# A change to a kernel

A Trainium2 kernel in raw Bass. Each change is traced through the code before it is run; then its result is given, and at the end why.

## The inputs

From the reference program:

~~~python
kernel_name = 'mk_adj_resnorm_d2_adj_r2_21b5a4'
_drawn_inputs = setup_inputs
def setup_inputs(seed: int=0):
    np.random.seed(seed)
    _w = jnp.asarray
    def _rec_inputs():
        import jax
        import jax.numpy as jnp
        _gk = jax.random.key(seed)
        x = -0.0005207 + 1.001 * jax.random.normal(jax.random.fold_in(_gk, 1), (4096, 128), jnp.float32)
        _a = jax.random.bernoulli(jax.random.fold_in(_gk, 2), 0.00390625, (4096, 4096))
        _a = jnp.logical_or(_a, jnp.swapaxes(_a, -1, -2))
        _a = jnp.logical_or(_a, jnp.eye(4096, dtype=bool))
        adj = _a.astype(jnp.int32)
        return (x, adj)
    x, adj = _rec_inputs()
    def _L0_gnn_setup():
        import jax, jax.numpy as jnp
        import numpy as np
        N, IN_DIM, OUT_DIM = (4096, 128, 128)
        NEG_INF = -1000000000.0
        key = jax.random.key(seed)
        k1, k2, k3, k4 = jax.random.split(key, 4)
        X = jax.random.normal(k1, (N, IN_DIM), dtype=jnp.float32)
        A = jax.random.randint(k2, (N, N), 0, 2).astype(jnp.int32)
        W_fc = jax.random.normal(k3, (IN_DIM, OUT_DIM), dtype=jnp.float32) * (1.0 / np.sqrt(IN_DIM))
        b_fc = jnp.zeros((OUT_DIM,), dtype=jnp.float32)
        w_att = jax.random.normal(k4, (2 * OUT_DIM,), dtype=jnp.float32) * (1.0 / np.sqrt(2 * OUT_DIM))
        b_att = jnp.zeros((), dtype=jnp.float32)
        return {'X': X, 'A': A, 'W_fc': W_fc, 'b_fc': b_fc, 'w_att': w_att, 'b_att': b_att}
    _L0_gnn_all = _L0_gnn_setup()
    _L0_gnn_in = {k: v for k, v in _L0_gnn_all.items() if k in ('W_fc', 'b_fc', 'w_att', 'b_att')}
    del _L0_gnn_all
    def _L1_gnn_setup():
        import jax, jax.numpy as jnp
        import numpy as np
        N = 4096
        D = 128
        NEG_SLOPE = 0.01
        MASK_VAL = -1000000000000.0
        key = jax.random.key(seed)
        k1, k2, k3, k4 = jax.random.split(key, 4)
        x = jax.random.normal(k1, (N, D), dtype=jnp.float32)
        adj = jax.random.randint(k2, (N, N), 0, 2, dtype=jnp.int32)
        W = jax.random.normal(k3, (D, D), dtype=jnp.float32) * (1.0 / np.sqrt(D))
        a = jax.random.normal(k4, (2 * D, 1), dtype=jnp.float32) * (1.0 / np.sqrt(2 * D))
        return {'x': x, 'adj': adj, 'W': W, 'a': a}
    _L1_gnn_all = _L1_gnn_setup()
    _L1_gnn_in = {k: v for k, v in _L1_gnn_all.items() if k in ('W', 'a')}
    del _L1_gnn_all
    return {'x': x, 'adj': adj, 'L0_gnn_W_fc': _L0_gnn_in['W_fc'], 'L0_gnn_b_fc': _L0_gnn_in['b_fc'], 'L0_gnn_w_att': _L0_gnn_in['w_att'], 'L0_gnn_b_att': _L0_gnn_in['b_att'], 'L1_gnn_W': _L1_gnn_in['W'], 'L1_gnn_a': _L1_gnn_in['a']}
def setup_inputs(seed=0):
    import zlib
    import numpy as np
    out = dict(_drawn_inputs(seed))
    spreads = {'L0_gnn_b_fc': (0.0, 0.1)}
    factors = {}
    for name, (base, spread) in spreads.items():
        noise = np.random.default_rng([zlib.crc32(name.encode()), seed]).standard_normal(out[name].shape)
        drawn = base * np.exp(spread * noise) if base else spread * noise
        out[name] = jnp.asarray(drawn.astype(out[name].dtype))
    for name, factor in factors.items():
        out[name] = (out[name] * factor).astype(out[name].dtype)
    return out
~~~

## The kernel

This version passes the check below. Parts that the changes do not touch are left out, as marked.

~~~python
import math
from contextlib import ExitStack
import concourse.bass as bass
from concourse import mybir
F32 = mybir.dt.float32
BF16 = mybir.dt.bfloat16
FP8 = mybir.dt.float8e4
U8 = mybir.dt.uint8
U16 = mybir.dt.uint16
I32 = mybir.dt.int32
ALU = mybir.AluOpType
ACT = mybir.ActivationFunctionType
AX = mybir.AxisListType
P = 128
N = 4096
D = 128
TILES = N // P
PAIRS = TILES // 2
GROUP = 4
GROUPS = TILES // GROUP
BANK = 512
MASK_BYTE = 64
LIMIT = 30.0
# ... lines 24 to 31 left out
COLS = D + 3
QUARTERS = 4
QW = N // QUARTERS
STEPS = GROUPS * QUARTERS
PREPS = TILES // GROUP
NB, NB2 = 5, 3
PARTS = ((0, 3), (3, NB))
# ... lines 39 to 55 left out
def fast_path(nc, ident, flag, x_rows, adj_rows, out_rows, w_fc, b_fc, w_att, b_att, w_gat, a_gat):
    with ExitStack() as ctx:
        sem = lambda name: ctx.enter_context(nc.semaphore(name))
# ... lines 59 to 61 left out
        def sb(name, shape, dt):
            size = mybir.dt.size(dt)
            for n in shape[1:]:
                size *= n
            offset = top[0]
            top[0] += -(-size // 32) * 32
            return at(name, shape, dt, offset)
        banks = ctx.enter_context(nc.psum_tensor("banks", [P, 8, BANK], F32))
        store = sb("store", [P, TILES, N], U8)
        x_sb = sb("x_sb", [P, TILES, D], F32)
        feat_at = top[0]
        feat = sb("feat", [P, TILES, 2, D], F32R)
# ... lines 74 to 81 left out
        back = sb("back", [P, COLS], F32)
        sdq = sb("sdq", [P, TILES, 4], F32)
        sd1 = sb("sd1", [P, TILES, 3], F32)
        lsum = sb("lsum", [P, TILES], F32)
        w_out = sb("w_out", [P, D + 1], F32)
        held = sb("held", [P, TILES, 2], F32)
# ... lines 88 to 94 stand in the diff
        dots, m_sum = sb("dots", [P, GROUP, 2], F32), sb("m_sum", [P, GROUP, 2], F32)
        bad, bad1, warm = sb("bad", [P, 3], F32), sb("bad1", [P, 1], F32), sb("warm", [P, 1], F32)
        KB = 1024
# ... lines 98 to 113 left out
        def prep(tile, start, shape):
            n = 1
            for m in shape:
                n *= m
# ... lines 118 to 132 stand in the diff
        turned = banks[:, 0:4, :].rearrange("p b c -> p (b c)").bitcast(BF16).rearrange(
            "p (s t q l) -> p s t q l", s=2, t=GROUP, q=4)
        acc = banks[:, 4:6, :]
        def rows_of(first):
            return banks[:, first:first + 2, 0:2 * COLS].rearrange("p a (b c) -> p a b c", b=2)
# ... lines 138 to 153 stand in the diff
            "dots_ready", "shift1_ready", "normed", "x1_summed", "dots_out"))
        held_ready, low_ready, fac_ready, nlow_ready, bad_ready, bad_step = (sem(n) for n in (
            "held_ready", "low_ready", "fac_ready", "nlow_ready", "bad_ready", "bad_step"))
        bad_summed, flag_ready, spread, grown = (sem(n) for n in ("bad_summed", "flag_ready", "spread", "grown"))
        sums_act, sums_dve, feats_ready, late_feats_ready, excess_ready, weights_ready, used = (sem(n) for n in (
            "sums_act", "sums_dve", "feats_ready", "late_feats_ready", "excess_ready", "weights_ready", "used"))
        acc_done, projected, linv_ready, exp_ready, elu_ready, y_ready = (sem(n) for n in (
            "acc_done", "projected", "linv_ready", "exp_ready", "elu_ready", "y_ready"))
        chain, var_ready, var_step, rstd_ready, shift_ready, out_act, out_dve, out_done = (sem(n) for n in (
            "chain", "var_ready", "var_step", "rstd_ready", "shift_ready", "out_act", "out_dve", "out_done"))
        def rows(g):
            return slice(GROUP * g, GROUP * (g + 1))
        def masks(k, n):
            g, q = k // QUARTERS, 4 * (k % QUARTERS) + n
# ... lines 168 to 173 stand in the diff
            return slice(0, GROUP * EARLY) if n == 0 else slice(GROUP * EARLY, TILES)
        def sums_of(g):
            return grow_a[:, g * BANK:(g + 1) * BANK] if g < NB else grow_b[:, (g - NB) * BANK:(g - NB + 1) * BANK]
        def acc_of(g):
            return banks[:, BANK_OF[g], :]
# ... lines 179 to 182 left out
        def slots(g):
            return banks[:, 2 * slot(g):2 * slot(g) + 2, :].rearrange("p a (b c) -> p (a b) c", b=2)
        def positive(g):
            return pos_tiles[0 if g < NB else g - NB + 1].rearrange("p (t f) -> p t f", f=D)
        block = ctx.enter_context(nc.Block())
# ... lines 188 to 193 stand in the diff
            for i, (k, t, s, freed) in enumerate(plan):
                if freed:
                    sp.wait_ge(converted, freed)
                g, c = k // QUARTERS, k % QUARTERS
                sp.dma_start(landing(i), adj_rows[2 * g + t // 2, t % 2, :, c * QW:(c + 1) * QW]
                             ).then_inc(adj_landed[s], 16)
            for g in range(GROUPS):
                sp.wait_ge(out_dve, g + 1)
                if g >= NB:
                    sp.wait_ge(out_act, g - NB + 1)
                sp.dma_start(out_rows[:, 2 * g:2 * g + 2, :],
                             y[:, rows(g), :].rearrange("p (q b) f -> p q (b f)", b=2)).then_inc(out_done, 16)
            sp.wait_ge(out_done, 16 * GROUPS)
        @block.gpsimd
        def _(pool):
            nc.gpsimd.memset(ident[:, :], 0.0).then_inc(pool_step, 1)
            pool.wait_ge(pool_step, 1)
            nc.gpsimd.affine_select(out=ident[:, :], in_=ident[:, :], compare_op=ALU.not_equal, fill=1.0,
                                    base=0, pattern=[[-1, P]], channel_multiplier=1).then_inc(ident_ready, 1)
            pool.wait_ge(ident_ready, 1)
            nc.gpsimd.tensor_copy(ident16[:, :], ident[:, :]).then_inc(ident16_ready, 1)
            nc.gpsimd.memset(ones, 1.0).then_inc(consts_ready, 1)
            nc.gpsimd.memset(eps[:, :], EPS).then_inc(consts_ready, 1)
# ... lines 217 to 226 stand in the diff
                nc.gpsimd.tensor_tensor(var1[:, :], mv1[:, :, 1], eps[:, :], ALU.add).then_inc(pool_root, 1)
                pool.wait_ge(pool_root, 3 * g + 1)
                nc.gpsimd.tensor_tensor(rstd1[:, :], var1[:, :], minus_half[:, :], ALU.pow).then_inc(rstd1_ready, 1)
            def finish_dots(g):
                nc.gpsimd.tensor_tensor(m_sum[:, :, :], mv1[:, :, 0:1].to_broadcast([P, GROUP, 2]),
                                        a_sum[:, :].rearrange("p (o c) -> p o c", o=1).to_broadcast([P, GROUP, 2]),
                                        ALU.mult).then_inc(pool_root, 1)
# ... lines 234 to 239 left out
                nc.gpsimd.tensor_tensor(sd1[:, rows(g), 0:2], m_sum[:, :, :],
                                        rstd1[:, :].rearrange("p (t o) -> p t o", o=1).to_broadcast([P, GROUP, 2]),
                                        ALU.mult).then_inc(dots_out, 1)
            def root(g):
                pool.wait_ge(var_ready, g + 1)
                nc.gpsimd.tensor_tensor(var[:, rows(g)], mv[:, rows(g), 1], eps[:, :], ALU.add).then_inc(var_step, 1)
# ... lines 246 to 261 left out
            pool.wait_ge(back_ready, 1)
# ... lines 263 to 267 left out
            pool.wait_ge(converted, len(plan))
# ... lines 269 to 276 left out
            for g in range(NB + 1, GROUPS - 1):
                residual(g)
            for g in range(NB, GROUPS):
# ... lines 280 to 290 stand in the diff
                act.wait_ge(x_turned, p + 1)
                if p >= 2:
                    act.wait_ge(h_ready, p - 1)
                nc.scalar.copy(xT[p % 2], acc[:, 1 - p % 2, :]).then_inc(xT_ready, 1)
            def exp_logits(p):
# ... lines 296 to 308 stand in the diff
                nc.scalar.copy(store[:, rows(g), c * QW:(c + 1) * QW].bitcast(U16),
# ... lines 310 to 315 stand in the diff
            def take_sums(g):
                act.wait_ge(ring_used, 4 * QUARTERS * (g + 1))
                if g >= 1:
                    act.wait_ge(fin_ready, g)
                nc.scalar.copy(sums[:, :], acc[:, g % 2, :]).then_inc(sums_out, 1)
            def norm1(g):
                act.wait_ge(shift1_ready, g + 1)
                act.wait_ge(rstd1_ready, g + 1)
                for n in range(GROUP):
                    last = nc.scalar.activation(x_sb[:, GROUP * g + n, :], y1[:, n, :], ACT.Identity,
                                                bias=shift1[:, n:n + 1], scale=rstd1[:, n:n + 1])
                last.then_inc(normed, 1)
# ... lines 328 to 331 left out
            def grow_out(g):
                act.wait_ge(spread, g + 1)
                act.wait_ge(ring_used, 4 * (29 if g < 4 else 30 if g < NB else STEPS))
                nc.scalar.activation(sums_of(g), spread_at(g), ACT.Exp, scale=0.99).then_inc(grown, 1)
            def sums_off(share):
                for g in range(NB * share, GROUPS if share else NB, 2):
                    act.wait_ge(acc_done, g + 1)
                    nc.scalar.copy(sums_of(g), acc_of(g)).then_inc(sums_act, 1)
            def features(j, u):
                nc.scalar.activation(feats[:, u, 0:D - 1], x_sb[:, bass.ds(j, 1), 0:D - 1].rearrange("p o f -> p (o f)"),
                                     ACT.Identity, bias=nlow[:, bass.ds(j, 1)], scale=low[:, bass.ds(j, 1)])
                nc.scalar.copy(feats[:, u, D - 1:D], low[:, bass.ds(j, 1)]).then_inc(feats_ready, 1)
# ... lines 344 to 346 left out
            def excess_part(j, u, c):
                first, end = PARTS[c]
# ... lines 349 to 355 left out
            def second_share(j):
                if j == 0:
                    act.wait_ge(grown, GROUPS)
# ... lines 359 to 363 left out
            def elu_parts(g):
# ... lines 365 to 370 left out
                for n in range(GROUP):
                    last = nc.scalar.activation(positive(g)[:, n, :], slots(g)[:, n, 0:D], ACT.Relu,
# ... lines 373 to 380 stand in the diff
                if p + 2 < PREPS:
                    turn_out(p + 2)
# ... lines 383 to 428 stand in the diff
            act.wait_ge(low_ready, 2)
            act.wait_ge(fac_ready, 2)
# ... lines 431 to 450 left out
        def _(dve):
            steps = [0]
            def link(ins):
                steps[0] += 1
                ins.then_inc(prep_step, 1)
                dve.wait_ge(prep_step, steps[0])
            def convert(i):
                s = plan[i][2]
                dve.wait_ge(adj_landed[s], 16 * (1 + sum(p[2] == s for p in plan[:i])))
                if i >= 6:
                    dve.wait_ge(mask_turned, i - 5)
                nc.vector.tensor_scalar(mask8[:, i % 6, :], landing(i), 0.0, float(MASK_BYTE), ALU.is_gt, ALU.mult
# ... lines 463 to 489 stand in the diff
            def take_weights():
                last_row, total = h_ps[:, 0, 0, 0:D + 2], h_ps[:, 0, 1, 0:4]
                dve.wait_ge(w_made, 1)
                nc.vector.tensor_tensor(w_out[:, 0:D], w1[:, 0:D], last_row[:, 0:D], ALU.subtract)
                nc.vector.tensor_copy(w_out[:, D:D + 1], ident[:, P - 1:P])
                nc.vector.tensor_copy(a_sum[:, :], total[:, 0:2])
                nc.vector.tensor_copy(back[:, 0:D - 1], ident[:, 0:D - 1])
                nc.vector.tensor_scalar(back[:, D - 1:D], ident[:, P - 1:P], -1.0, None, ALU.add)
# ... lines 498 to 513 stand in the diff
                                        .to_broadcast([P, 2, 2, 4]), ALU.add)
                dve.wait_ge(e_held, p + 1)
                nc.vector.tensor_tensor(gv[:, :, :, 0:D - 1], hp[:, :, :, 0:D - 1],
# ... lines 517 to 522 stand in the diff
            def f_link(ins, g, n):
                ins.then_inc(fin_step, 1)
                dve.wait_ge(fin_step, 3 * g + n)
            def sums_in(g):
                dve.wait_ge(fin_ready, g + 1)
                gl = lsum[:, rows(g)]
# ... lines 529 to 537 left out
                for n in range(GROUP):
                    last = nc.vector.scalar_tensor_tensor(out=y1[:, n, :], in0=h_ps[:, n // 2, n % 2, 0:D],
# ... lines 540 to 552 left out
            def shifts1(g):
                dve.wait_ge(rstd1_ready, g + 1)
                dve.wait_ge(var1_ready, g + 1)
                nc.vector.scalar_tensor_tensor(out=shift1[:, :], in0=mv1[:, :, 0], scalar=-1.0, in1=rstd1[:, :],
                                               op0=ALU.mult, op1=ALU.mult).then_inc(shift1_ready, 1)
            def total(g):
                dve.wait_ge(normed, g + 1)
                nc.vector.tensor_reduce(sd1[:, rows(g), 2], x_sb[:, rows(g), :], AX.X, ALU.add).then_inc(x1_summed, 1)
# ... lines 561 to 564 left out
            def shift_features(n):
                dve.wait_ge(low_ready, n + 1)
                dve.wait_ge(x1_summed, EARLY if n == 0 else GROUPS)
                nc.vector.scalar_tensor_tensor(out=nlow[:, batch(n)], in0=low[:, batch(n)], scalar=-1.0 / D,
                                               in1=sd1[:, batch(n), 2], op0=ALU.mult, op1=ALU.mult).then_inc(nlow_ready, 1)
            def find_bad():
                nc.vector.tensor_reduce(bad[:, 0:1], sdq[:, :, 0:2], AX.XY, ALU.max, apply_absolute_value=True)
                nc.vector.tensor_reduce(bad[:, 1:2], sd1[:, :, 0:2], AX.XY, ALU.max, apply_absolute_value=True)
                nc.vector.tensor_reduce(bad[:, 2:3], lsum[:, :], AX.X, ALU.min).then_inc(bad_step, 1)
# ... lines 574 to 577 left out
                nc.vector.tensor_reduce(bad1[:, :], bad[:, :], AX.X, ALU.add).then_inc(bad_ready, 1)
# ... lines 579 to 588 left out
            def mask_part(q, u, c):
                mask_in(q, u, ring[u][c], *PARTS[c], NC * (2 * q + u) + c + 1)
# ... lines 591 to 601 left out
            def invert(g):
                dve.wait_ge(projected, g + 1)
                chained(nc.vector.tensor_scalar(linv[:, rows(g)], slots(g)[:, :, D], TINY, None, ALU.max))
                nc.vector.reciprocal(linv[:, rows(g)], linv[:, rows(g)]).then_inc(linv_ready, 1)
            def elu(g):
                dve.wait_ge(exp_ready, g + 1)
                nc.vector.scalar_tensor_tensor(out=y[:, rows(g), :], in0=y[:, rows(g), :], scalar=1.0,
                                               in1=positive(g), op0=ALU.min, op1=ALU.add).then_inc(elu_ready, 1)
# ... lines 610 to 621 left out
            def norm(g):
                dve.wait_ge(rstd_ready, g + 1)
                nc.vector.scalar_tensor_tensor(out=shift[:, rows(g)], in0=mv[:, rows(g), 0], scalar=-1.0,
                                               in1=rstd[:, rows(g)], op0=ALU.mult, op1=ALU.mult).then_inc(shift_ready, 1)
                dve.wait_ge(shift_ready, g + 1)
                for t in range(GROUP * g + (0 if g < NB else GROUP // 2), GROUP * (g + 1)):
                    last = nc.vector.tensor_scalar(y[:, t, :], y[:, t, :], rstd[:, t:t + 1], shift[:, t:t + 1],
                                                   ALU.mult, ALU.add)
                last.then_inc(out_dve, 1)
# ... lines 631 to 656 stand in the diff
                    sums_in(g - 1)
                if s == 2 and g >= 1:
# ... lines 659 to 661 left out
                if s == 0 and g >= 2:
                    total(g - 2)
                if k == STEPS - 4:
# ... lines 665 to 691 stand in the diff
            for q in range(PAIRS):
                second_share(q, 0)
# ... lines 694 to 722 left out
        def _(pe):
# ... lines 724 to 739 left out
            def turn_masks(i):
                k, t, _, _ = plan[i]
                if i == 0:
                    pe.wait_ge(dconst_ready, 1)
                if t == 0 and k >= 2:
                    pe.wait_ge(stored, k - 1)
                pe.wait_ge(converted, i + 1)
                rows_ = mask8[:, i % 6, :].bitcast(BF16)
                for m in range(4):
                    last = nc.tensor.transpose(turned[:, k % 2, t, m, :], rows_[:, m * P:(m + 1) * P], ident16[:, :])
                last.then_inc(mask_turned, 1)
            def aggregate(k, n):
                g, c = k // QUARTERS, k % QUARTERS
                q = 4 * c + n
                if c == 0 and n == 0 and g >= 2:
# ... lines 755 to 761 stand in the diff
                                                ring1[:, n, b * GROUP * P:(b + 1) * GROUP * P],
                                                start=(q == 0 and b == 0 and part == 0),
                                                stop=(q == PAIRS - 1 and b == 1 and part == 1))
                last.then_inc(ring_used, 1)
            def rows_back(g):
                if g == 0:
                    pe.wait_ge(back_ready, 1)
                else:
                    pe.wait_ge(fin_read, g)
                if g == GROUPS - 1:
                    pe.wait_ge(grown, NB)
# ... lines 773 to 777 left out
            def spread_sources(g):
                pe.wait_ge(held_ready, 1 if g < EARLY else 2)
                if g == 0:
                    pe.wait_ge(sums_out, GROUPS - 1)
                elif g < 3:
                    pe.wait_ge(fin_read, GROUPS - 1)
                elif g < NB:
                    pe.wait_ge(grown, g - 2)
                elif g == NB:
                    pe.wait_ge(sums_out, GROUPS)
                    pe.wait_ge(fin_read, GROUPS)
                to = spread_at(g)
                for n in range(GROUP):
                    last = nc.tensor.transpose(to[:, n * P:(n + 1) * P],
                                               held[:, g * GROUP + n, 0:1].to_broadcast([P, P]), ident[:, :])
                last.then_inc(spread, 1)
            def weighted(j, u, c, last=False):
                pe.wait_ge(weights_ready, NC * j + c + 1)
                first, end = PARTS[c]
                for g in range(first, end):
                    at_ = (g - first) * BANK
                    ins = nc.tensor.matmul(acc_of(g), feats[:, u, :], ring[u][c][:, at_:at_ + BANK],
                                           start=isinstance(j, int) and j == 0, stop=last)
                    if last:
                        ins.then_inc(acc_done, 1)
                if not last:
                    ins.then_inc(used, 1)
            def first_share(j, u, last=False):
                pe.wait_ge(feats_ready, j + 1)
                for c in range(NC):
                    weighted(j, u, c, last)
            def second_share(j):
                pe.wait_ge(late_feats_ready, j + 1)
                pe.wait_ge(weights_ready, NC * TILES + j + 1)
                if j == 0:
                    pe.wait_ge(grown, GROUPS)
# ... lines 814 to 822 left out
            def project(g):
# ... lines 824 to 831 left out
                elif g >= 2:
                    pe.wait_ge(exp_ready, g - 1)
                for n in range(GROUP):
                    last = nc.tensor.matmul(slots(g)[:, n, 0:D + 1], sums_of(g)[:, n * P:(n + 1) * P], w_out[:, :],
# ... lines 836 to 848 stand in the diff
            for p in range(PREPS):
# ... lines 850 to 858 stand in the diff
            nc.tensor.matmul(h_ps[:, 0, 1, 0:4], ones, w1[:, D:D + 4], start=True, stop=True).then_inc(w_made, 1)
            for k in range(1, STEPS):
                g, s = (k - 1) // QUARTERS, (k - 1) % QUARTERS
                for i in half(k, 0):
                    turn_masks(i)
                if k < STEPS - 1:
                    for i in half(k, 1):
                        turn_masks(i)
                if k == STEPS - 2:
# ... lines 868 to 889 stand in the diff
            rows_back(GROUPS - 1)
            weighted(1, 1, 1)
# ... lines 892 to 912 left out
def general_layer(nc, ident, flag, x, x_sb, h_sb, adj, out, w, bias, att_row, b_att, masked, leaky):
    tag = f"general{int(leaky)}_"
    with ExitStack() as ctx:
        sb = lambda name, shape, dt: ctx.enter_context(nc.sbuf_tensor(name, shape, dt))
        sem = lambda name: ctx.enter_context(nc.semaphore(name))
        w_sb, bias_sb, b_att_sb = sb(tag + "w", [P, D], F32), sb(tag + "bias", [P, D], F32), sb(tag + "b_att", [P, 1], F32)
# ... lines 919 to 924 left out
        neg_max, total, linv = sb(tag + "neg_max", [P, 1], F32), sb(tag + "total", [P, 1], F32), sb(tag + "linv", [P, 1], F32)
        weightsT = sb(tag + "wT", [P, 2, GROUP * P], F32)
# ... lines 927 to 931 left out
        (landed, xt_ready, xt_turned, xT_ready, h_done, sd_ready, row_made, row_ready, adj_landed, adj_read,
         max_ready, exp_done, turned, turned_out, summed, low_ready, low_exp, var_ready, std_ready, tile_done, out_done,
         one, two, consts_ready) = (sem(tag + n) for n in (
# ... lines 935 to 938 left out
        ONE, TWO = 4, 13 + 2 * leaky
        block = ctx.enter_context(nc.Block())
        @block.sync
        def _(sp):
            with sp.If(sp.value_load(flag[0:1, 0:1]) != 0):
                if x is not None:
                    sp.dma_start(x_sb[:, :, :], x.rearrange("(t p) f -> p t f", p=P)).then_inc(landed, 16)
                sp.dma_start(w_sb[:, :], w).then_inc(landed, 16)
                sp.dma_start(att_sb[:, :, :].rearrange("p s d -> p (s d)"), att_row.to_broadcast([P, 2 * D])
                             ).then_inc(landed, 16)
                if bias is not None:
                    sp.dma_start(bias_sb[:, :], bias.to_broadcast([P, D])).then_inc(landed, 16)
                if b_att is not None:
                    sp.dma_start(b_att_sb[:, :], b_att.to_broadcast([P, 1])).then_inc(landed, 16)
                sp.dma_start(adj_t[:, :], adj[0]).then_inc(adj_landed, 16)
                with sp.Fori(1, TILES) as t:
                    sp.wait_ge(adj_read, t)
                    sp.dma_start(adj_t[:, :], adj[bass.ds(t, 1)].rearrange("o p j -> p (o j)")).then_inc(adj_landed, 16)
                if out is not None:
                    sp.wait_ge(tile_done, 2 * TILES)
                    sp.dma_start(out.rearrange("(t p) f -> p t f", p=P), x_sb[:, :, :]).then_inc(out_done, 16)
                    sp.wait_ge(out_done, 16)
        @block.gpsimd
        def _(pool):
            with pool.If(pool.value_load(flag[0:1, 0:1]) != 0):
# ... lines 964 to 968 left out
                last.then_inc(consts_ready, 1)
# ... lines 970 to 1023 left out
        def _(dve):
            def links(t, sem_, per_tile):
                n = [0]
                def link(ins):
                    n[0] += 1
                    ins.then_inc(sem_, 1)
                    dve.wait_ge(sem_, per_tile * t + n[0])
                return link
            with dve.If(dve.value_load(flag[0:1, 0:1]) != 0):
                dve.wait_ge(landed, 16 * LOADS)
                dve.wait_ge(consts_ready, 1)
                with dve.Fori(0, TILES) as t:
                    link = links(t, one, ONE)
# ... lines 1037 to 1047 left out
                with dve.Fori(0, TILES) as t:
                    link = links(t, two, TWO)
# ... lines 1050 to 1094 left out
def build(nc, x, adj, w_fc, b_fc, w_att, b_att, w_gat, a_gat, out):
    x_rows, adj_rows, out_rows = views(x, adj, out)
    with ExitStack() as last:
        ident = last.enter_context(nc.sbuf_tensor("ident", [P, P], F32))
# ... lines 1099 to 1118 left out
~~~

## The check

Each version is built for the chip and then run in the instruction-level simulator with its race detector on. The run must end, and the outputs must be finite and agree with the reference within bounds. A version can fail by a data race, a semaphore race, a deadlock, NaN or inf, wrong values, a read of memory that it has not written, or a refusal by the build. The simulator fills memory that was never written with NaN and refuses most reads of bytes that still belong to an earlier tile.

## Change 1, to the kernel above

~~~diff
--- before.py
+++ after.py
@@ -88,7 +88,8 @@
         fac, low, nlow = (sb(n, [P, TILES], F32) for n in ("fac", "low", "nlow"))
         eps, minus_half = sb("eps", [P, GROUP], F32), sb("minus_half", [P, GROUP], F32)
         minus1, one = sb("minus1", [P, 1], F32), sb("one", [P, 1], F32)
-        b_col, row_mean = sb("b_col", [P, 1], F32), sb("row_mean", [P, 1], F32)
+        b_col, row_mean, b_att_sb = (sb(n, [P, 1], F32) for n in ("b_col", "row_mean", "b_att_sb"))
+        a_cols = sb("a_cols", [P, 4], F32)
         dconst, w1sd, a_sum = sb("dconst", [P, 4], F32), sb("w1sd", [P, 4], F32), sb("a_sum", [P, 2], F32)
         linv1, var1, rstd1, shift1 = (sb(n, [P, GROUP], F32) for n in ("linv1", "var1", "rstd1", "shift1"))
         stats1, mv1 = sb("stats1", [P, GROUP, 6], F32), sb("mv1", [P, GROUP, 2], F32)
@@ -118,15 +119,14 @@
             flat = store[:, tile, :].bitcast(F32)[:, start:start + n]
             return flat if len(shape) == 1 else flat.rearrange("p (a c) -> p a c", a=shape[0])
         xT = [prep(20, 512 * n, [GROUP * P]) for n in range(2)]
-        g32 = [prep(21, 512 * n, [GROUP, D]) for n in range(2)]
+        g32 = [prep(tile, 512 * n, [GROUP, D]) for tile in (21, 18) for n in range(2)]
         w0, w1 = prep(22, 0, [D]), prep(22, 128, [D + 4])
-        wcat, last_rep, bias_row, ones = (prep(22, n, [w]) for n, w in ((384, COLS), (640, P), (768, D), (896, P)))
-        w_prod, w_prod1 = (prep(23, 256 * n, [2, D]) for n in range(2))
-        row_in = prep(19, 0, [5 * D + 1])[0:1, :]
-        att_row, gat_row = (banks[:, 0, 2 * D * n:2 * D * (n + 1)].rearrange("p (s d) -> p s d", s=2) for n in range(2))
-        bias_ps, b_att_ps, b_col_ps = banks[:, 1, 0:D], banks[:, 1, D:D + 1], banks[:, 1, D + 2:D + 3]
+        wcat, last_rep, bias_last, ones = (prep(22, n, [w]) for n, w in ((384, COLS), (640, P), (768, D), (896, P)))
+        wT = prep(23, 0, [2 * D])
+        w_ps, wa_ps = banks[:, 0, 0:2 * D], banks[:, 1, 0:6]
         plan = pieces()
         first_of = [GROUP * k for k in range(STEPS + 1)]
+        emptied = [max(i for i, p in enumerate(plan) if p[2] == n) + 1 for n in range(4)]
         def landing(i):
             s = plan[i][2]
             return adj_sb[:, s, :] if s < 4 else store[:, TILES - 8 + s - 4, :].bitcast(I32)
@@ -138,16 +138,16 @@
         h_ps = rows_of(6)
         h_prep = (rows_of(6), rows_of(2))
         x_landed = [sem(f"x_landed{g}") for g in range(4)]
-        w_landed, w1_landed = sem("w_landed"), sem("w1_landed")
+        w_landed, a_landed, bias_landed = sem("w_landed"), sem("a_landed"), sem("bias_landed")
         adj_landed = [sem(f"adj_landed{s}") for s in range(SLOTS)]
         ident_ready, ident16_ready, consts_ready, pool_step, warm_ready = (sem(n) for n in (
             "ident_ready", "ident16_ready", "consts_ready", "pool_step", "warm_ready"))
-        prep_step, w0_ready, w1sd_ready, w_made, back_ready, dconst_ready, rows_spread, bias_out = (sem(n) for n in (
-            "prep_step", "w0_ready", "w1sd_ready", "w_made", "back_ready", "dconst_ready", "rows_spread", "bias_out"))
+        prep_step, w0_ready, w1sd_ready, w_made, back_ready, dconst_ready, w_turned, wT_ready, wa_done = (sem(n) for n in (
+            "prep_step", "w0_ready", "w1sd_ready", "w_made", "back_ready", "dconst_ready", "w_turned", "wT_ready", "wa_done"))
         x_turned, xT_ready, h_ready, e_ready, e_held, g_ready, hi_ready, feat_ready = (sem(n) for n in (
             "x_turned", "xT_ready", "h_ready", "e_ready", "e_held", "g_ready", "hi_ready", "feat_ready"))
-        converted, mask_turned, stored, grown_act, grown_dve, ring_used = (sem(n) for n in (
-            "converted", "mask_turned", "stored", "grown_act", "grown_dve", "ring_used"))
+        converted, mask_turned, stored, stored_dve, grown_act, grown_dve, ring_used = (sem(n) for n in (
+            "converted", "mask_turned", "stored", "stored_dve", "grown_act", "grown_dve", "ring_used"))
         sums_out, fin_ready, fin_read, fin_step, var1_ready, pool_root, rstd1_ready = (sem(n) for n in (
             "sums_out", "fin_ready", "fin_read", "fin_step", "var1_ready", "pool_root", "rstd1_ready"))
         dots_ready, shift1_ready, normed, x1_summed, dots_out = (sem(n) for n in (
@@ -168,6 +168,17 @@
             return store[:, rows(g), 2 * P * q:2 * P * (q + 1)].rearrange("p t (l b) -> p b t l", b=2)
         def ring_slot(n):
             return ring1[:, n, :].rearrange("p (b t l) -> p b t l", b=2, t=GROUP)
+        def by_act(k):
+            return (0, 2) if k < STEPS - 3 else (0,)
+        def by_dve(k):
+            return tuple(n for n in range(4) if n not in by_act(k))
+        def grown_count(k, n):
+            mine = by_act if n in by_act(k) else by_dve
+            return sum(len(mine(i)) for i in range(k)) + mine(k).index(n) + 1
+        def half_store(copy, h):
+            g, c, first = GROUPS - 1, QUARTERS - 1, GROUP * (GROUPS - 1) + 2 * h
+            return copy(store[:, first:first + 2, c * QW:(c + 1) * QW].bitcast(U16),
+                        turned[:, (STEPS - 1) % 2, 2 * h:2 * h + 2].rearrange("p t q l -> p t (q l)").bitcast(U16))
         def half(k, h):
             return [i for i in range(first_of[k], first_of[k + 1]) if plan[i][1] // 2 == h]
         def batch(n):
@@ -188,6 +199,8 @@
         @block.sync
         def _(sp):
             sp.dma_start(w0, w_fc).then_inc(w_landed, 16)
+            for s in range(2):
+                sp.dma_start(a_cols[:, s:s + 1], w_att.rearrange("(s d o) -> s d o", s=2, o=1)[s]).then_inc(a_landed, 16)
             for g in range(4):
                 sp.dma_start(x_sb[:, 8 * g:8 * g + 8, :].rearrange("p (q b) f -> p q (b f)", b=2),
                              x_rows[:, 4 * g:4 * g + 4, :]).then_inc(x_landed[g], 16)
@@ -217,10 +230,11 @@
             nc.gpsimd.memset(minus_half[:, :], -0.5).then_inc(consts_ready, 1)
             nc.gpsimd.memset(minus1[:, :], -1.0).then_inc(consts_ready, 1)
             nc.gpsimd.memset(one[:, :], 1.0).then_inc(consts_ready, 1)
-            pool.wait_ge(consts_ready, 5)
+            nc.gpsimd.memset(bias_last, 0.0).then_inc(consts_ready, 1)
+            pool.wait_ge(consts_ready, 6)
             def last_part(p):
                 pool.wait_ge(hi_ready, p + 1)
-                nc.gpsimd.tensor_tensor(feat[:, rows(p), 1, :], g32[p % 2], feat[:, rows(p), 0, :].bitcast(F32),
+                nc.gpsimd.tensor_tensor(feat[:, rows(p), 1, :], g32[p % 4], feat[:, rows(p), 0, :].bitcast(F32),
                                         ALU.subtract).then_inc(feat_ready, 1)
             def root1(g):
                 pool.wait_ge(var1_ready, g + 1)
@@ -280,11 +294,13 @@
                 root(g)
         @block.scalar
         def _(act):
-            act.dma_start(row_in[:, 0:2 * D], w_att.rearrange("(o d) -> o d", o=1)).then_inc(w1_landed, 16)
-            act.dma_start(row_in[:, 2 * D:4 * D], a_gat.rearrange("d o -> o d")).then_inc(w1_landed, 16)
             act.dma_start(w1[:, 0:D], w_gat).then_inc(w_landed, 16)
-            act.dma_start(row_in[:, 4 * D:5 * D], b_fc.rearrange("(o d) -> o d", o=1)).then_inc(w1_landed, 16)
-            act.dma_start(row_in[:, 5 * D:5 * D + 1], b_att).then_inc(w1_landed, 16)
+            for s in range(2):
+                act.dma_start(a_cols[:, 2 + s:3 + s], a_gat.rearrange("(s d) o -> s d o", s=2)[s]).then_inc(a_landed, 16)
+            act.dma_start(b_col[:, :], b_fc.rearrange("(d o) -> d o", o=1)).then_inc(a_landed, 16)
+            act.dma_start(b_att_sb[:, :], b_att.to_broadcast([P, 1])).then_inc(a_landed, 16)
+            act.wait_ge(consts_ready, 6)
+            act.dma_start(bias_last[P - 1:P, :], b_fc.rearrange("(o d) -> o d", o=1)).then_inc(bias_landed, 16)
             act.wait_ge(warm_ready, 1)
             nc.scalar.activation(warm[:, :], warm[:, :], ACT.Exp)
             def turn_out(p):
@@ -296,13 +312,13 @@
                 act.wait_ge(h_ready, p + 1)
                 if p == 0:
                     act.wait_ge(dconst_ready, 1)
-                if p >= 2:
-                    act.wait_ge(feat_ready, p - 1)
-                nc.scalar.activation(g32[p % 2].rearrange("p (a b) c -> p a b c", b=2)[:, :, :, D - 1],
+                if p >= 4:
+                    act.wait_ge(feat_ready, p - 3)
+                nc.scalar.activation(g32[p % 4].rearrange("p (a b) c -> p a b c", b=2)[:, :, :, D - 1],
                                      h_prep[p % 2][:, :, :, D], ACT.Exp, bias=dconst[:, 1:2]).then_inc(e_ready, 1)
             def first_part(p):
                 act.wait_ge(g_ready, p + 1)
-                nc.scalar.copy(feat[:, rows(p), 0, :], g32[p % 2]).then_inc(hi_ready, 1)
+                nc.scalar.copy(feat[:, rows(p), 0, :], g32[p % 4]).then_inc(hi_ready, 1)
             def store_masks(k):
                 act.wait_ge(mask_turned, first_of[k + 1])
                 g, c = k // QUARTERS, k % QUARTERS
@@ -310,6 +326,8 @@
                                turned[:, k % 2].rearrange("p t q l -> p t (q l)").bitcast(U16)).then_inc(stored, 1)
             def widen(k, n):
                 act.wait_ge(stored, k + 1)
+                if k == STEPS - 1:
+                    act.wait_ge(stored_dve, 1)
                 if k >= 1:
                     act.wait_ge(ring_used, 4 * (k - 1) + n + 1)
                 nc.scalar.copy(ring_slot(n), masks(k, n)).then_inc(grown_act, 1)
@@ -373,8 +391,6 @@
                                                 scale=linv[:, GROUP * g + n:GROUP * g + n + 1])
                 last.then_inc(exp_ready, 1)
             turn_out(0)
-            act.wait_ge(rows_spread, 1)
-            nc.scalar.copy(bias_row, bias_ps).then_inc(bias_out, 1)
             turn_out(1)
             exp_logits(0)
             for p in range(PREPS):
@@ -383,46 +399,55 @@
                 if p + 1 < PREPS:
                     exp_logits(p + 1)
                 first_part(p)
-            store_masks(0)
+                if p == PREPS - 2:
+                    store_masks(0)
             for k in range(1, STEPS + 1):
                 g, s = (k - 1) // QUARTERS, (k - 1) % QUARTERS
                 if s == 0 and g >= 1:
                     take_sums(g - 1)
-                widen(k - 1, 0)
-                widen(k - 1, 2)
+                for n in by_act(k - 1):
+                    widen(k - 1, n)
                 if k == STEPS - 3:
                     exps(0)
                 if k == STEPS - 2:
                     grow_out(0)
                 if k == STEPS - 1:
-                    for b in range(1, NB):
-                        grow_out(b)
-                    act.wait_ge(grown, NB)
+                    grow_out(1)
+                    grow_out(2)
                     act.wait_ge(fac_ready, 1)
                     act.wait_ge(nlow_ready, 1)
                     act.wait_ge(low_ready, 1)
-                    act.wait_ge(consts_ready, 5)
+                    act.wait_ge(consts_ready, 6)
+                    act.wait_ge(grown, 3)
                     excess_part(0, 0, 0)
-                if k < STEPS:
+                if k < STEPS - 1:
                     store_masks(k)
-                if s == 3 and g >= 1:
+                elif k == STEPS - 1:
+                    act.wait_ge(mask_turned, first_of[k] + 2)
+                    half_store(nc.scalar.copy, 0).then_inc(stored, 1)
+                if s == 3 and 1 <= g < GROUPS - 1:
                     norm1(g - 1)
-                if k == STEPS - 1:
-                    act.wait_ge(converted, len(plan))
-                    features(0, 0)
+            act.wait_ge(converted, emptied[3])
+            features(0, 0)
+            grow_out(3)
+            grow_out(4)
+            act.wait_ge(grown, NB)
             act.wait_ge(ring_used, 4 * (STEPS - 1))
             excess_part(0, 0, 1)
             features(1, 1)
+            act.wait_ge(converted, len(plan))
             excess_part(1, 1, 0)
             take_sums(GROUPS - 1)
             excess_part(1, 1, 1)
             for j in range(2, 2 * PLAIN):
                 first_share(j, j % 2)
-                if j == 4:
+                if j == 2:
+                    norm1(GROUPS - 2)
+                if j == 5:
                     norm1(GROUPS - 1)
-                if j == 6:
+                if j == 7:
                     exps(1)
-                if j == 7:
+                if j == 8:
                     for g in range(NB, GROUPS):
                         grow_out(g)
             act.wait_ge(nlow_ready, 2)
@@ -463,27 +488,21 @@
                                         ).then_inc(converted, 1)
             def first_weights():
                 dve.wait_ge(w_landed, 16 * 2)
-                dve.wait_ge(rows_spread, 1)
-                link(nc.vector.tensor_tensor(w_prod, att_row, w0.rearrange("p (o d) -> p o d", o=1)
-                                             .to_broadcast([P, 2, D]), ALU.mult))
-                nc.vector.tensor_reduce(wcat[:, D - 1:D + 1], w_prod, AX.X, ALU.add)
                 link(nc.vector.tensor_reduce(row_mean[:, :], w0, AX.X, ALU.add))
-                nc.vector.tensor_tensor(w_prod1, gat_row, w1[:, 0:D].rearrange("p (o d) -> p o d", o=1)
-                                        .to_broadcast([P, 2, D]), ALU.mult)
+                dve.wait_ge(w_turned, 1)
+                nc.vector.tensor_copy(wT, w_ps).then_inc(wT_ready, 1)
                 link(nc.vector.tensor_scalar(row_mean[:, :], row_mean[:, :], 1.0 / D, None, ALU.mult))
-                nc.vector.tensor_reduce(w1sd[:, 0:2], w_prod1, AX.X, ALU.add)
-                link(nc.vector.tensor_scalar(wcat[:, 0:D - 1], w0[:, 0:D - 1], row_mean[:, :], None, ALU.subtract))
-                nc.vector.tensor_copy(wcat[:, D + 1:D + 3], w1sd[:, 0:2]).then_inc(w0_ready, 1)
-            def constants():
+                nc.vector.tensor_scalar(wcat[:, 0:D - 1], w0[:, 0:D - 1], row_mean[:, :], None, ALU.subtract)
+                nc.vector.memset(dconst[:, 2:4], 0.0)
+                dve.wait_ge(a_landed, 16 * 6)
+                dve.wait_ge(wa_done, 1)
+                nc.vector.tensor_copy(wcat[:, D - 1:D + 3], wa_ps[:, 0:4]).then_inc(w0_ready, 1)
+                nc.vector.tensor_copy(w1sd[:, 0:2], wa_ps[:, 2:4])
+                nc.vector.tensor_copy(dconst[:, 1:2], wa_ps[:, 5:6])
+                nc.vector.tensor_tensor(dconst[:, 0:1], wa_ps[:, 4:5], b_att_sb[:, :], ALU.add).then_inc(dconst_ready, 1)
+            def second_weights():
                 dve.wait_ge(ident_ready, 1)
-                dve.wait_ge(bias_out, 1)
-                nc.vector.memset(dconst[:, 2:4], 0.0)
-                nc.vector.tensor_copy(b_col[:, :], b_col_ps)
-                link(nc.vector.tensor_tensor(w_prod, att_row, bias_row.rearrange("p (o d) -> p o d", o=1)
-                                             .to_broadcast([P, 2, D]), ALU.mult))
-                link(nc.vector.tensor_reduce(dconst[:, 0:2], w_prod, AX.X, ALU.add))
-                nc.vector.tensor_tensor(dconst[:, 0:1], dconst[:, 0:1], b_att_ps, ALU.add).then_inc(dconst_ready, 1)
-            def second_weights():
+                dve.wait_ge(dconst_ready, 1)
                 nc.vector.tensor_copy(last_rep, ident[:, P - 1:P].to_broadcast([P, P]))
                 link(nc.vector.tensor_scalar(w1sd[:, 2:4], w1sd[:, 0:2], b_col[:, :], None, ALU.mult))
                 nc.vector.tensor_copy(w1[:, D:D + 4], w1sd[:, :]).then_inc(w1sd_ready, 1)
@@ -498,16 +517,16 @@
                 nc.vector.tensor_copy(back[:, D:D + 1], ident[:, P - 1:P])
                 link(nc.vector.tensor_tensor(back[:, D + 1:D + 3], w1sd[:, 0:2], last_row[:, D:D + 2], ALU.subtract))
                 link(nc.vector.tensor_copy(w1sd[:, 2:4], total[:, 2:4]))
-                nc.vector.scalar_tensor_tensor(out=back[:, 0:D], in0=bias_row, scalar=ident[:, P - 1:P],
-                                               in1=back[:, 0:D], op0=ALU.mult, op1=ALU.add)
+                dve.wait_ge(bias_landed, 16)
+                nc.vector.tensor_tensor(back[:, 0:D], back[:, 0:D], bias_last, ALU.add)
                 nc.vector.scalar_tensor_tensor(out=back[:, D + 1:D + 3], in0=w1sd[:, 2:4], scalar=ident[:, P - 1:P],
                                                in1=back[:, D + 1:D + 3], op0=ALU.mult, op1=ALU.add
                                                ).then_inc(back_ready, 1)
             def weigh(p):
-                hp, gv = h_prep[p % 2], g32[p % 2].rearrange("p (a b) c -> p a b c", b=2)
+                hp, gv = h_prep[p % 2], g32[p % 4].rearrange("p (a b) c -> p a b c", b=2)
                 dve.wait_ge(e_ready, p + 1)
                 dve.wait_ge(dconst_ready, 1)
-                nc.vector.tensor_scalar(g32[p % 2][:, :, D - 1], g32[p % 2][:, :, D - 1], math.exp(LIMIT),
+                nc.vector.tensor_scalar(g32[p % 4][:, :, D - 1], g32[p % 4][:, :, D - 1], math.exp(LIMIT),
                                         math.exp(-LIMIT), ALU.min, ALU.max).then_inc(e_held, 1)
                 nc.vector.tensor_tensor(sdq[:, rows(p), :].rearrange("p (a b) c -> p a b c", b=2), hp[:, :, :, D - 1:D + 3],
                                         dconst[:, :].rearrange("p (a b c) -> p a b c", a=1, b=1)
@@ -517,6 +536,8 @@
                                         gv[:, :, :, D - 1:D].to_broadcast([P, 2, 2, D - 1]), ALU.mult).then_inc(g_ready, 1)
             def widen(k, n):
                 dve.wait_ge(stored, k + 1)
+                if k == STEPS - 1:
+                    dve.wait_ge(stored_dve, 1)
                 if k >= 1:
                     dve.wait_ge(ring_used, 4 * (k - 1) + n + 1)
                 nc.vector.tensor_copy(ring_slot(n), masks(k, n)).then_inc(grown_dve, 1)
@@ -631,26 +652,35 @@
             steps.append(0)
             nc.vector.memset(warm[:, :], 0.0).then_inc(warm_ready, 1)
             first_weights()
-            constants()
             for p in range(PREPS):
                 weigh(p)
                 if p == 1:
                     second_weights()
-                if p >= GROUP:
-                    convert(p - GROUP)
+                if 2 <= p < 2 + GROUP:
+                    convert(p - 2)
             for k in range(1, STEPS + 1):
                 g, s = (k - 1) // QUARTERS, (k - 1) % QUARTERS
                 if k < STEPS:
                     for i in half(k, 0):
                         convert(i)
-                widen(k - 1, 1)
                 if k == STEPS - 1:
-                    widen(k - 1, 3)
+                    for n in by_dve(k - 1):
+                        widen(k - 1, n)
+                elif k < STEPS:
+                    widen(k - 1, 1)
                 if k < STEPS:
                     for i in half(k, 1):
                         convert(i)
-                if k < STEPS - 1 or k == STEPS:
-                    widen(k - 1, 3)
+                if k < STEPS - 1:
+                    for n in by_dve(k - 1)[1:]:
+                        widen(k - 1, n)
+                if k == STEPS - 1:
+                    mask_part(0, 0, 0)
+                    dve.wait_ge(mask_turned, len(plan))
+                    half_store(nc.vector.tensor_copy, 1).then_inc(stored_dve, 1)
+                if k == STEPS:
+                    for n in by_dve(k - 1):
+                        widen(k - 1, n)
                 if k == 1:
                     take_weights()
                 if s == 1 and g >= 1:
@@ -665,27 +695,25 @@
                     hold(0)
                 if k == STEPS - 2:
                     shift_features(0)
-                if k == STEPS - 1:
-                    mask_part(0, 0, 0)
             mask_part(0, 0, 1)
             mask_part(0, 1, 0)
             mask_part(0, 1, 1)
             for j in range(2, 2 * PLAIN):
                 for c in range(NC):
                     mask_part(j // 2, j % 2, c)
-                if j == 2:
+                if j == 3:
+                    total(GROUPS - 2)
                     sums_in(GROUPS - 1)
-                if j == 3:
+                if j == 4:
                     statistics1(GROUPS - 1)
-                if j == 4:
-                    total(GROUPS - 2)
+                if j == 5:
                     shifts1(GROUPS - 1)
-                if j == 5:
+                if j == 6:
                     total(GROUPS - 1)
                     hold(1)
-                if j == 6:
+                if j == 7:
                     shift_features(1)
-                if j == 7:
+                if j == 8:
                     find_bad()
             with dve.Fori(PLAIN, PAIRS) as q:
                 first_share(q)
@@ -755,7 +783,7 @@
                     pe.wait_ge(sums_out, g - 1)
                 if g == 0:
                     pe.wait_ge(feat_ready, q // 2 + 1)
-                pe.wait_ge(grown_act if n % 2 == 0 else grown_dve, 2 * k + n // 2 + 1)
+                pe.wait_ge(grown_act if n in by_act(k) else grown_dve, grown_count(k, n))
                 for b in range(2):
                     for part in range(2):
                         last = nc.tensor.matmul(acc[:, g % 2, :], feat[:, 2 * q + b, part, :],
@@ -836,13 +864,16 @@
                                             start=True, stop=True)
                 last.then_inc(projected, 1)
             pe.wait_ge(ident_ready, 1)
-            pe.wait_ge(consts_ready, 5)
-            pe.wait_ge(w1_landed, 16 * 4)
-            nc.tensor.matmul(banks[:, 0, :], ones[0:1, :], row_in[:, 0:4 * D], start=True, stop=True)
-            nc.tensor.matmul(banks[:, 1, 0:D + 1], ones[0:1, :], row_in[:, 4 * D:5 * D + 1], start=True, stop=True)
-            nc.tensor.matmul(b_col_ps, row_in[:, 4 * D:5 * D], ones[0:1, 0:1], start=True, stop=True
-                             ).then_inc(rows_spread, 1)
+            pe.wait_ge(w_landed, 16 * 2)
+            nc.tensor.transpose(w_ps[:, 0:D], w0, ident[:, :])
+            nc.tensor.transpose(w_ps[:, D:2 * D], w1[:, 0:D], ident[:, :]).then_inc(w_turned, 1)
             turn_x(0)
+            pe.wait_ge(wT_ready, 1)
+            pe.wait_ge(a_landed, 16 * 6)
+            nc.tensor.matmul(wa_ps[:, 0:2], wT[:, 0:D], a_cols[:, 0:2], start=True, stop=True)
+            nc.tensor.matmul(wa_ps[:, 2:4], wT[:, D:2 * D], a_cols[:, 2:4], start=True, stop=True)
+            nc.tensor.matmul(wa_ps[:, 4:6], b_col[:, :].to_broadcast([P, P]), a_cols[:, 0:2], start=True, stop=True
+                             ).then_inc(wa_done, 1)
             turn_x(1)
             pe.wait_ge(w0_ready, 1)
             pe.wait_ge(ident16_ready, 1)
@@ -850,9 +881,8 @@
                 make_h(p)
                 if p + 2 < PREPS:
                     turn_x(p + 2)
-                if p > GROUP:
-                    turn_masks(p - GROUP - 1)
-            turn_masks(GROUP - 1)
+                if 3 <= p < 3 + GROUP:
+                    turn_masks(p - 3)
             pe.wait_ge(g_ready, PREPS)
             pe.wait_ge(w1sd_ready, 1)
             nc.tensor.matmul(h_ps[:, 0, 0, 0:D + 2], last_rep, w1[:, 0:D + 2], start=True, stop=True)
@@ -868,22 +898,21 @@
                     spread_sources(0)
                 for n in range(4):
                     aggregate(k - 1, n)
+                    if k == STEPS - 1 and n % 2 == 1:
+                        turn_masks(half(k, 1)[n // 2])
+                if k == STEPS - 2:
+                    for b in range(1, 4):
+                        spread_sources(b)
                 if k == STEPS - 1:
-                    spread_sources(3)
                     spread_sources(4)
-                    for i in half(k, 1):
-                        turn_masks(i)
-                if k == STEPS - 2:
-                    spread_sources(1)
-                    spread_sources(2)
                 if s == 0 and g >= 1:
                     rows_back(g - 1)
-            pe.wait_ge(feats_ready, 1)
-            pe.wait_ge(stored, STEPS - 1)
-            weighted(0, 0, 0)
             for n in range(4):
                 aggregate(STEPS - 1, n)
+            pe.wait_ge(feats_ready, 1)
+            weighted(0, 0, 0)
             pe.wait_ge(stored, STEPS)
+            pe.wait_ge(stored_dve, 1)
             weighted(0, 0, 1)
             pe.wait_ge(feats_ready, 2)
             weighted(1, 1, 0)
~~~

### Trace

1. Hunks in order.
- Buffers: adds `b_att_sb` and `a_cols` (about 64 bytes after padding).
- Scratch: `g32` gets four buffers (tiles 21, 18), `bias_last` and `wT` replace the row scratch, `w_ps` is bank 0 and `wa_ps` bank 1, and `emptied` is new.
- Semaphores: `a_landed`, `bias_landed`, `w_turned`, `wT_ready`, `wa_done` and `stored_dve` are new.
- Helpers: `by_act`, `by_dve`, `grown_count`, `half_store`.
- Queues: column DMAs on SP and ACT, a sixth const memset, and pool reading `g32[p % 4]`.
- ACT: earlier `store_masks(0)`, fewer late widens, `grow_out(3)` and `grow_out(4)` after `features(0, 0)`, `norm1` moved.
- DVE: weights from PSUM, earlier converts, half of the last store, jobs moved later in j.
- PE: weight transposes, earlier mask turns, `spread_sources(3)` one step earlier, `weighted(0, 0, 0)` after the last `aggregate` without its `stored` wait.

2. Do the landing counts match? `w_landed`: w0 on SP and w1 on ACT give 32, and `16 * 2` is awaited. `a_landed`: two att halves, two gat halves, `b_col` and `b_att_sb` make six, so 96, the value both waits use. `bias_landed` has one DMA. The consts are ones, eps, minus_half, minus1, one and bias_last: six. Every wait takes the full count.

3. Is the weight arithmetic equal? w0 is [in, out], so its transpose as stationary operand with `a_cols[:, 0:2]` gives w0 @ a. The broadcast `b_col` gives b·a on every partition, and DVE adds `b_att_sb` to column 0. The operands are SBUF and the outputs PSUM. Three starts in bank 1 clear bits, not data, and nothing accumulates there. `bias_last` is zero except row 127, which equals the former bias times the last identity column. Values agree.

4. Same-engine reads on DVE: `row_mean` is linked after each write. `second_weights` reads `w1sd` and now waits `dconst_ready`, raised by a later DVE instruction. PE overwrites bank 0 or 1 with `turn_masks(0)` only after `dconst_ready`, which follows the reads of `w_ps` and `wa_ps`.

5. `g32` reuse: `exp_logits(4)` waits `feat_ready` 1, the pool's last read of buffer 0; `exp_logits(7)` waits 4. Each buffer is 512 words, so two fill a 4096-byte tile. Tile 18 is first stored at k=16. Closed.

6. Early masks: DVE converts 0..3 at p=2..5 and PE turns 0..3 at p=3..6. PE at p=6 needs `converted` 4, given after `weigh(5)`. `store_masks(0)` at ACT p=6 waits `mask_turned` 4, also met. Piece 0..3 goes to s=0, banks 0 and 1, while `h_prep` uses 6, 7 and 2, 3.

7. Widen counts: k<29 gives ACT (0,2) and DVE (1,3); k=29..31 gives ACT (0,) and DVE (1,2,3). `grown_count(29, 0)` is 58+1 and `grown_count(29, 2)` is 58+2. DVE issues 1, then 2, 3 at loop k=30, and all three at k=31 and 32. Orders agree.

8. Last store: pieces 124, 125 fill bank 2 and 126, 127 bank 3. ACT waits `first_of[31] + 2` = 126 and DVE 128, so the copies use separate banks. `turn_masks(126)` after `aggregate(30, 1)` needs `converted` 127, which DVE reaches after its widens of step 30; these need `ring_used` at most 120. No cycle. The widens of step 31 wait for both `stored` 32 and `stored_dve` 1.

9. `excess_part(0, 0, 0)` lost the `ring_used` 120 wait of `grow_out(4)`. Could step 29 still be reading feat? `grow_out(1)` waits `spread` 2, from a transpose PE issues after `aggregate(29, 3)`. MATMULs complete in program order by the Trainium skill's TensorE page, so 120 is implied.

10. Which banks do the spreads use? The `spread_at` line is left out, but the waits narrow it. Spread 0 waits `sums_out` 7, the evacuation of acc for g=6, bank 4. Spreads 1 and 2 wait `fin_read` 7, which frees `h_ps`, banks 6 and 7. Beside `held_ready` 1, spread 3 waits only `grown` 1, so it reuses spread 0's bank: 4. Banks 0..3 hold turned masks and bank 5 sums g=7. Spread 4 waits `grown` 2 and takes spread 1's bank.

11. Which banks does `weighted` use for g=0..4? Five full banks, while `rows_back(7)` writes 6 and 7 during that accumulation and bank 5 is held until `take_sums(7)`. That leaves 0..4. `BANK_OF` itself is not printed. The earlier PE code placed part 0 (g=0..2) behind `stored` 31, which frees 0 and 1 but not 2 or 3, and part 1 (g=3, 4) behind `stored` 32, which frees 2 and 3. The fitting assignment puts bank 4 in part 0.

12. Is bank 4 free at the new `weighted(0, 0, 0)`? Its waits are `feats_ready` 1 and `weights_ready` 1, and the preceding aggregates wait for step 31's widens. Formerly ACT ran `grow_out` 1..4 and `act.wait_ge(grown, NB)` before `features(0, 0)`, so `feats_ready` implied spread 3 had been read. ACT now runs `features(0, 0)`, then `grow_out(3)`. `excess_part(0, 0, 0)` waits `grown` 3, covering spreads 0..2, so `weights_ready` 1 does not cover spread 3 either. PE's own last such wait is `grown` 2 in `spread_sources(4)`. Nothing orders the matmul start into bank 4 after ACT's Exp read of it. The Trainium skill's PSUM page makes a TensorE write beside a ScalarE read in one bank and quadrant a collision.

13. Part 1 is ordered: `excess_part(0, 0, 1)` follows `grown` 5. `rows_back(7)` waits `grown` 5 too.

14. y1 reuse: `total(6)` waits `normed` 7 before `sums_in(7)`. ACT gives it after j=2, before DVE needs it at j=3. The j==8 jobs need 2*PLAIN above 8; PLAIN is left out, so no fault is claimed.

15. Weighing: setup, counts and the split store hold. The forecast fault is the unordered write by `weighted(0, 0, 0)` over spread 3 while `grow_out(3)` still has to read it, resting on the bank assignment deduced from the waits. A hang from the j==8 jobs would come later. A data race is expected.

Verdict before the run: it fails with a data race (chance of passing: 34 in 100).

### Result

The version failed with a data race.

~~~text
PsumBankConflict: PSUM bank conflict (core 0): PE WRITE(banks) and the earlier Activation READ(banks) both use PSUM bank 4, partitions 0-31, and nothing orders them: the earlier instruction is Activation instruction #164 and engine PE is only synchronized with Activation instructions through #163.
Prior Instruction I-1034 : ACT Activation wait:S[ring_used]>=116 out=[dt.float32@grow_a_89_set+1536:[[2560, 128], [1, 512]]] in=[dt.float32@banks_set+2048:[[4096, 128], [1, 512]], 0, 0.99, 0] func=ActivationFunctionType.Exp  update:S[grown]++1
Current Instruction I-4103 :  PE Matmult wait:S[weights_ready]>=1 out=[dt.float32@banks_set+2048:[[4096, 128], [1, 512]]] in=[dt.float32@ring_00_90_set:[[1536, 128], [1, 512]], dt.float32@feats_103_set:[[640, 128], [1, 128]]] start_tensor_calc=True stop_tensor_calc=False tile_size=(128, 128) tile_position=(0, 0) 
~~~

## Trying a fix

Step 12 found this fault. Activation instruction #164 is `grow_out(3)`: output offset 1536 is 3 * 512, input offset 2048 is bank 4. The Matmult waiting `weights_ready` 1 is `weighted(0, 0, 0)`. PE needs `grown` 4 there; the later `features(0, 0)` order can stay.

~~~diff
--- before.py
+++ after.py
@@ -911,4 +911,5 @@
                 aggregate(STEPS - 1, n)
             pe.wait_ge(feats_ready, 1)
+            pe.wait_ge(grown, 4)
             weighted(0, 0, 0)
             pe.wait_ge(stored, STEPS)
~~~

The fourth `grown` increment belongs to `grow_out(3)`, so bank 4 is read before PE starts there. ACT needs `spread` 4 and `ring_used` 116 for it, both raised earlier by PE, so the wait closes no cycle. Part 1 and `rows_back(7)` already follow `grown` 5. The risk left is a second fault, above all the jobs at `j == 8`, which never run if `2 * PLAIN` is 8. Chance of passing: 77 in 100.

The patched version passed the check.

The run confirms that `pe.wait_ge(grown, 4)` orders bank 4's matmul after its last read; the patched version was not run on a chip. The patch cures the fault and keeps the whole change. It gives up only the overlap of `weighted(0, 0, 0)` with `grow_out(3)`. Issuing `grow_out(3)` before `features(0, 0)` on ACT would also do. Whether `2 * PLAIN` is 8, as the try allowed, rests on a left-out line. The pass speaks against it.

## Why change 1 failed

By the Trainium skill's PSUM page, a TensorE write and a ScalarE read of one bank and quadrant need an order between them, since the chip neither arbitrates nor stalls such a pair. If the two overlap, it raises `PSUM_COLLISION` and the read is mostly wrong. A matmul that came first would replace the source values.

Before the change, `act.wait_ge(grown, NB)` stood ahead of `features(0, 0)`, so `feats_ready` covered the read.

The trace in hindsight. The forecast was right, and by the true cause. Step 12 decided it.

Steps 10 and 11 rested on the left-out `spread_at` and `BANK_OF` lines and deduced bank 4 from the waits; the message confirms the bank, and `ring_00` as the matmul operand fits part 0. Step 14 left `PLAIN` open. The patched version leaves those j jobs as they were and passes, so the hang that step 15 allowed for did not come, and no second fault showed.

To carry over. When producer work is reordered on one engine, list for each PSUM bank the last reads that a consumer's semaphore used to imply by position in the queue, and check that each still precedes that increment or is covered by another wait before the bank's next matmul.
